# A change to a kernel

A Trainium2 kernel in raw Bass. Each change is traced through the code before it is run; then its result is given, and at the end why.

## The inputs

From the reference program:

~~~python
kernel_name = 'mk_prb_d2_jaxref_r8_d4d57d'
~~~

The reference program's inputs, by name, type and shape:

~~~text
L0_attn_X: float32 [8, 256, 128]
L0_attn_ln_g: float32 [128]
L0_attn_ln_b: float32 [128]
L0_attn_W_up1: float32 [256, 128]
L0_attn_conv_w: float32 [256, 1, 4]
L0_attn_conv_b: float32 [256]
L0_attn_W_ll: float32 [288, 256]
L0_attn_b_ll: float32 [288]
L0_attn_A_log: float32 [256, 16]
L0_attn_W_up2: float32 [256, 128]
L0_attn_W_down: float32 [128, 256]
L0_attn_b_down: float32 [128]
L0_ffn_Wr: float32 [128, 8]
L0_ffn_W1: float32 [8, 128, 512]
L0_ffn_b1: float32 [8, 512]
L0_ffn_W2: float32 [8, 512, 128]
L0_ffn_b2: float32 [8, 128]
L1_attn_Wq: float32 [8, 16, 16]
L1_attn_Wk: float32 [8, 16, 16]
L1_attn_Wv: float32 [8, 16, 16]
L1_attn_W1: float32 [128, 128]
L1_attn_W2: float32 [128, 128]
L1_attn_gn_w: float32 [128]
L1_attn_gn_b: float32 [128]
L1_ffn_Wr: float32 [128, 16]
L1_ffn_br: float32 [16]
L1_ffn_W1: float32 [16, 128, 512]
L1_ffn_b1: float32 [16, 512]
L1_ffn_W2: float32 [16, 512, 128]
L1_ffn_b2: float32 [16, 128]
~~~

## The kernel

This version passes the check below. Parts that the changes do not touch are left out, as marked.

~~~python
from contextlib import ExitStack
import concourse.bass as bass
from concourse import mybir
F32 = mybir.dt.float32
BF16 = mybir.dt.bfloat16
I32 = mybir.dt.int32
U32 = mybir.dt.uint32
ALU = mybir.AluOpType
ACT = mybir.ActivationFunctionType
AX = mybir.AxisListType
P = 128
NB, L = 8, 256
T = NB * L
NT = T // P
CH = 512
NC = T // CH
DI, N, K = 256, 16, 4
# ... lines 18 to 21 left out
E0, KTOP = 8, (T * 2) // 8
# ... lines 23 to 29 left out
SC = 384
EPS = 1e-5
# ... lines 32 to 38 stand in the diff
    def __call__(self, ins):
        ins.then_inc(self.sem, 1)
# ... lines 41 to 43 left out
    def more(self, ins):
        ins.then_inc(self.sem, 1)
        self.n = self.n + 1
        self.calls += 1
    def loop(self, i, per):
        self.start, self.per, self.calls = self.n, per, 0
        self.n = self.start + i * per
    def end(self, count):
        assert self.calls == self.per, self.calls
        self.n = self.start + count * self.per
def layer_pair(nc, x, cf, mask_d, bits_i, bits_f, cols, conv_t, w_up1, w_up2, w_ll, a_log, a_log_t, w_down,
               wr0, w1_0, w2_0, b2_0, wq, wk, wv, wg, wo, wr1, br1, w1_1, w2_1, b_1, out):
    ctx = ExitStack()
    with ctx:
# ... lines 58 to 64 left out
        xn = xnw[:, :, 0:P]
# ... lines 66 to 69 left out
        w2b = sb("w2b", [P, 2, HC, P])
        xm = sb("xm", [P, NH2, T])
        gate = sb("gate", [P, NH2, T])
        delta = sb("delta", [P, NH2, T])
        zbuf = sb("zbuf", [P, 4, 2, L])
        arena = sb("arena", [P, E1 * HID])
        abar = arena[:, 0:4096].rearrange("p (a b l) -> p a b l", a=8, b=2)
# ... lines 77 to 93 left out
        cfs = sb("cfs", [P, 129 + 128 + 128 + 128 + 1])
        iota_p = cfs[:, 385:513]
        iota_k = iota_p[:, 0:SLOTT]
        own_p = cfs[:, 513:514]
        bid = cfs[:, 0:129]
        ones_f = cfs[:, 129:257]
        iota_e = iota_p[:, 0:E1]
        onesb = sb("onesb", [P, P], BF16)
        ltri = sb("ltri", [P, P], BF16)
        selb = sb("selb", [P, N, P], BF16)
        NCOL = cols.shape[1]
        colv = sb("colv", [P, NCOL])
        nega = sb("nega", [P, NH2, N])
        inva = sb("inva", [P, NH2, N])
        invat = sb("invat", [N, DI])
# ... lines 109 to 120 left out
        bis = early[:, 0:3 * ROUNDS * E0].bitcast(I32).rearrange("p (r c e) -> p r c e", c=3, e=E0)
        bfs = early[:, 512:512 + 3 * ROUNDS * E0].rearrange("p (r c e) -> p r c e", c=3, e=E0)
        cmp3 = early[:, 1024:1024 + 3 * P // 2].bitcast(BF16).rearrange("p (c t e) -> p c t e", c=3, e=E0)
        eqb = early[:, 1280:1280 + P // 2].bitcast(BF16).rearrange("p (t e) -> p t e", e=E0)
        cmpb = cmp3[:, 0, :, :]
        thr = sb("thr", [P, E0], I32)
        cand = sb("cand", [P, 3, E0], I32)
        inc = sb("inc", [P, 3, E0])
        gain = sb("gain", [P, E0], I32)
        cnt = sb("cnt", [P, 3, E0])
# ... lines 131 to 135 left out
        quot = early[:, 1664:1792].rearrange("p (t e) -> p t e", e=E0)
        four = early[:, 2048:2560].rearrange("p (m q) -> p m q", q=4)
        posi, quoi, modi = (early[:, 2560 + 128 * k:2688 + 128 * k].bitcast(I32) for k in range(3))
        chb = cmp3[:, 1, :, :]
        zf = zbuf[:, :, :, :].rearrange("p a b l -> p (a b l)")
        place = zf[:, 0:P].rearrange("p (t e) -> p t e", e=E0)
        tokp = zf[:, 128:640].bitcast(BF16).rearrange("p (t e q c) -> p t e q c", t=NT, e=E0, q=4)
# ... lines 143 to 145 left out
        exps = [zf[:, 1024 + CH * c:1024 + CH * (c + 1)] for c in (0, 1)] + [hb[:, CH * c:CH * (c + 1)] for c in range(2, 6)]
        logs, rests = ([arena[:, o + CH * c:o + CH * (c + 1)] for c in range(6)] for o in (4096, 0))
# ... lines 148 to 228 left out
        S = {n: sem(n) for n in names}
        block = ctx.enter_context(nc.Block())
        def expert_steps(stages):
            for s in range(AHEAD, E0 + 3):
                for lag, f in stages:
                    if 0 <= s - lag < E0:
# ... lines 235 to 241 stand in the diff
                for lag, f in stages:
                    k = t - lag
# ... lines 244 to 247 left out
            with eng.Fori(0, SLOTT // 8 - 1) as i:
# ... lines 249 to 256 left out
        def later(k, n):
            return not isinstance(k, int) or k >= n
        dve_at = {}
        @block.vector
        def _(dve):
# ... lines 262 to 265 left out
            def norm_stats(source, nth, q):
                for t in range(4 * q, 4 * q + 4):
                    link.more(V.bn_stats(bn[:, t, 0:6], source[:, t, :]))
                dve.wait_ge(S["dve_link"], link.n)
                for t in range(4 * q, 4 * q + 4):
                    link.more(V.bn_aggr(bn[:, t, 6:8], bn[:, t, 0:6]))
                dve.wait_ge(S["dve_link"], link.n)
                link(V.tensor_scalar(bn[:, 4 * q:4 * q + 4, 8], bn[:, 4 * q:4 * q + 4, 7], EPS, None, ALU.add))
                dve_at[nth, q] = link.n
            def normalize(dst, source, nth, q):
                dve.wait_ge(S["norm_root"], 4 * nth + q + 1)
                link(V.reciprocal(bn[:, 4 * q:4 * q + 4, 10], bn[:, 4 * q:4 * q + 4, 9]))
                for t in range(4 * q, 4 * q + 4):
                    link.more(V.tensor_scalar(dst[:, t, :], source[:, t, :], bn[:, t, 6:7], bn[:, t, 10:11],
                                              ALU.subtract, ALU.mult))
                dve.wait_ge(S["dve_link"], link.n)
                dve.sem_inc(S["norm_ready"], 1)
            def normalize_by(nth, q):
# ... lines 284 to 286 left out
                V.scalar_tensor_tensor(out=bn[:, t, 11], in0=bn[:, t, 6], scalar=-1.0, in1=bn[:, t, 10],
                                       op0=ALU.mult, op1=ALU.mult).then_inc(S["shift_ready"], 1)
# ... lines 289 to 295 stand in the diff
                elif part:
                    normalize(dst, source, nth, q)
# ... lines 298 to 301 left out
            dve.sem_inc(S["dve_done"], 2)
            def softmax_less_max(E, ready, count, ps, nth):
                s = sc[:, :, 0:E]
                dve.wait_ge(S[ready], count)
                link(V.tensor_reduce(sm[:, 0, :], ps, AX.X, ALU.max))
                link(V.tensor_tensor(s, ps, bc(sm[:, 0, :], E), ALU.subtract))
                dve_at[nth] = link.n
            def softmax_scale(E, nth):
                s = sc[:, :, 0:E]
                dve.wait_ge(S["sm_exp"], nth)
                link(V.tensor_reduce(sm[:, 1, :], s, AX.X, ALU.add))
# ... lines 313 to 318 stand in the diff
                return ap[:, None, :].broadcast_to([P, NT, E0])
            tot = bank[5][:, 0:P].rearrange("p (t e) -> p t e", t=NT)
# ... lines 321 to 349 stand in the diff
            dve.wait_ge(S["cnt_out"], ROUNDS + 2)
            tie_rank, posn = (bank[4][:, o:o + P].rearrange("p (t e) -> p t e", t=NT) for o in (0, P))
            link(V.tensor_tensor(taken, tie_rank, per_e(need[:, :]), ALU.is_lt))
            link(V.tensor_tensor(taken, taken, eqb[:, :, :], ALU.mult))
            link(V.tensor_tensor(chb, taken, cmpb, ALU.add))
            dve.sem_inc(S["cnt_in"], 1)
            link(V.tensor_tensor(gts[:, :, :], chb, s0, ALU.mult))
# ... lines 357 to 401 stand in the diff
                dve.wait_ge(S["crow_ready"], b * 4 + (n2 + 1) // 2) if n2 or later(b, 1) else None
                dve.wait_ge(S["ab_free"], b * 16 + (s + 9))
                for r in range(1 if n2 % 2 else 2):
                    n = 2 * n2 + r
                    m = V.scalar_tensor_tensor(out=zb[:, s % 8, r, :], in0=zb[:, s % 8, r, :], scalar=inva[:, h, n:n + 1],
                                               in1=c_bank(n2)[:, r * L:(r + 1) * L], op0=ALU.mult, op1=ALU.mult)
                m.then_inc(S["p_ready"], 1)
            def finish(b, par):
# ... lines 410 to 416 left out
                dve.sem_inc(S["y_free"], 1)
                V.tensor_tensor(yg[:, par, :, :], yg[:, par, :, :], gate[:, :, bass.ds(b * L, L)], ALU.mult).then_inc(S["yg_ready"], 1)
            iota_ps = bank[7][:, P:2 * P]
            def one_hot(e):
                V.tensor_tensor(hot[e], (iota_ps if e > 2 else iota_p)[:, None, :].broadcast_to([P, NT, P]),
                                place[:, :, e:e + 1].broadcast_to([P, NT, P]), ALU.is_equal).then_inc(S["hot_ready"], 1)
# ... lines 423 to 427 left out
            def main(b, par, last=False):
                for s in range(16):
# ... lines 430 to 436 left out
                    for r in range(2):
                        m = V.tensor_tensor_scan(zb[:, s % 8, r, :], dw_bank(par, s)[:, r * L:(r + 1) * L], abar[:, s % 8, r, :],
                                                 0.0, ALU.add, ALU.mult)
                    m.then_inc(S["ab_free"], 1)
                    if s >= 1:
# ... lines 442 to 453 stand in the diff
            main(0, 0)
            with dve.Fori(0, 3) as i:
                link.loop(i, 4)
                main(i * 2 + 1, 1)
                main(i * 2 + 2, 0)
            link.end(3)
            main(7, 1, True)
            mult(7, 15)
            finish(7, 1)
            dve.sem_inc(S["dve_done"], 1)
            link(V.tensor_copy(iota_ps, iota_p))
            one_hot(3)
            for q in range(4):
                dve.wait_ge(S["pe_done"], q + 2)
                t = acc[:, 4 * q:4 * q + 4, :].rearrange("p t d -> p (t d)")
                V.tensor_tensor(t, t, bank[YM_BANK[q]][:, :], ALU.add).then_inc(S["dve_done"], 1)
            def gated(e):
# ... lines 471 to 478 left out
                V.tensor_tensor(y, y, xg[e][:, :, P + e:P + e + 1].broadcast_to([P, 4, P]), ALU.mult).then_inc(S["ye_ready"], 1)
            def row_sum(e):
# ... lines 481 to 483 left out
                dve.wait_ge(S["dve_link"], link.n)
                dve.sem_inc(S["row_sum"], 1)
# ... lines 486 to 490 left out
            dve.sem_inc(S["layer0"], 1)
# ... lines 492 to 678 left out
        def _(sp):
# ... lines 680 to 757 left out
            def load(k, u):
                if not isinstance(k, int):
                    sp.wait_ge(S[f"y_row{u % 4}"], (k - u) * 4 - 16 + 16 * (u // 4))
                sp.dma_start(xs[:, u, :], xd[bass.ds(k * P, P), :]).then_inc(S[f"rows_at{u}"], 16)
# ... lines 762 to 779 left out
        def _(pe):
# ... lines 781 to 785 left out
            for q in range(5):
                if q < 4:
                    pe.wait_ge(S["norm_ready"], q + 1)
                    transpose_norm(q)
                if q:
                    pe.wait_ge(S["ps_free"], q)
                    if q == 1:
                        pe.wait_ge(S["ld_r"], 16)
                    for t in range(4 * q - 4, 4 * q):
# ... lines 795 to 808 stand in the diff
                          start=True, stop=True).then_inc(S["cnt_out"], 1)
            def count_ties(k):
                pe.wait_ge(S["cnt_in"], ROUNDS + 1 + k)
                if k == 0:
                    pe.matmul(bank[5][:, 0:P], onesb[:, :], cmpb, start=True, stop=True).then_inc(S["cnt_out"], 1)
                else:
                    of, o = (eqb[:, :, :], bank[4][:, 0:P]) if k == 1 else (chb, bank[4][:, P:2 * P])
                    pe.matmul(o[:, 0:P], ltri[:, :], of, start=True, stop=False, skip_group_check=True)
# ... lines 817 to 819 left out
                    m.then_inc(S["cnt_out"], 1)
# ... lines 821 to 835 left out
            def pro2(b, par):
                pe.wait_ge(S["pro_xe"], b + 1)
                pe.sem_inc(S["pe_past"], 1)
# ... lines 839 to 878 left out
            def c_rows(b, par, n2):
                if n2 > 1 or later(b, 1):
                    pe.wait_ge(S["p_ready"], b * 16 + 2 * n2)
                for r in range(2):
                    m = pe.matmul(c_bank(n2)[:, r * L:(r + 1) * L], selb[:, 2 * n2 + r, :], csp[:, par, :], start=True, stop=True)
                m.then_inc(S["cbc_ready"], 1)
            def main(b, par, more):
                first = isinstance(b, int) and b == 0
                for s in range(16):
# ... lines 888 to 893 stand in the diff
                    o = dw_bank(par, s)[:, :].rearrange("p (n t) -> p n t", n=2)
                    pe.matmul(o[:, :, 0:P + 1], xT[:, par, 0, h * P:(h + 1) * P], bd[:, par, 0, 2 * n2:2 * n2 + 2, :],
# ... lines 896 to 900 left out
                    if not more and s - YLAG >= Y_BOTH:
# ... lines 902 to 906 left out
                    if more:
# ... lines 908 to 912 left out
                            pro3(b + 1, 1 - par)
                    if s == 10 and not first:
# ... lines 915 to 922 stand in the diff
                    count_ties(0)
                    count_ties(1)
# ... lines 925 to 930 stand in the diff
                    if q < 2:
                        for k in range(K):
# ... lines 933 to 940 left out
                    if j == NC - 1 and q == 0:
                        pe.wait_ge(S["rows_x"], 16)
                        pe.wait_ge(S["sum_ready"], 1)
                        pe.wait_ge(S["sp_free"], 6)
# ... lines 945 to 947 left out
            def steps(j):
                pe.wait_ge(S["psd_free"], 4 * j + 6)
                for h in range(NH2):
                    c = 2 * j + h
                    o = bank[(6 if j < NC - 1 else 0) + h]
                    if 0 < j < NC - 1:
                        pe.wait_ge(S["sp_free"], c - 1)
                    for kh in range(NH2):
                        rank(14 * j + 10 + 2 * h + kh)
                        m = pe.matmul(o[:, :], wll[:, kh, h * P:(h + 1) * P], xm[:, kh, j * CH:(j + 1) * CH],
                                      start=(kh == 0), stop=(kh == NH2 - 1))
                    m.then_inc(S["sp_ps"], 1)
            pe.wait_ge(S["ld_late"], 5 * 16)
            for j in range(NC):
# ... lines 962 to 968 stand in the diff
            main(0, 0, True)
            with pe.Fori(0, 3) as i:
# ... lines 971 to 1036 left out
                down0(e - 1)
            down0(E0 - 1)
# ... lines 1039 to 1047 stand in the diff
                    for b in range(2 * q - 2, 2 * q):
                        pe.wait_ge(S["ps_free"], 8 + q)
# ... lines 1050 to 1059 left out
            def project(b):
# ... lines 1061 to 1064 left out
                pe.sem_inc(S["pe_past"], 1)
# ... lines 1066 to 1209 left out
            def down(k, u):
# ... lines 1211 to 1215 left out
                pe.sem_inc(S["pe_past"], 1)
# ... lines 1217 to 1231 left out
        def _(act):
            link = Chain(act, S["act_link"])
            def norm_root(nth, q):
                act.wait_ge(S["dve_link"], dve_at[nth, q])
                nc.scalar.activation(bn[:, 4 * q:4 * q + 4, 9], bn[:, 4 * q:4 * q + 4, 8], ACT.Sqrt).then_inc(S["norm_root"], 1)
            def turned_out(q, first):
                act.wait_ge(S["ps_ready"], first + q + 1)
                nc.scalar.activation(xnT[:, q * CH:(q + 1) * CH], bank[q][:, :], ACT.Copy).then_inc(S["ps_free"], 1)
            def turned2_out(q):
                act.wait_ge(S["ps_ready"], 4 + q + 1)
                nc.scalar.activation(z2p[:, 2 * q:2 * q + 2, K - 1:K - 1 + L], bank[Z2_BANK[q]][:, :].rearrange("p (b l) -> p b l", b=2),
                                     ACT.Identity, scale=colv[:, C_LNG:C_LNG + 1], bias=colv[:, C_LNB:C_LNB + 1]
                                     ).then_inc(S["ps_free"], 1)
            def second_norm(q):
                act.wait_ge(S["shift_ready"], q + 1)
                for t in range(4 * q, 4 * q + 4):
                    m = nc.scalar.activation(z2[:, t, :], xn[:, t, :], ACT.Identity, scale=bn[:, t, 10:11], bias=bn[:, t, 11:12])
                m.then_inc(S["norm2_ready"], 1)
            z2 = hbuf[:, 0, :, :].rearrange("p c (q d) -> p (c q) d", d=P)
            for q in range(4):
# ... lines 1252 to 1280 stand in the diff
                    act.wait_ge(S["dw_ready"], b * 16 - 16)
                    act.wait_ge(S["cb_ready"], b - 1)
                    act.wait_ge(S["cbc_ready"], b * 8 - 8)
                nc.scalar.activation(xT[:, par, :, :].rearrange("p c d -> p (c d)"), bank[6][:, :], ACT.Copy).then_inc(S["ee"], 1)
# ... lines 1285 to 1289 left out
                nc.scalar.activation(csp[0:N, par, :], ccur[:, par, :], ACT.Copy).then_inc(S["pro_xe"], 1)
                act.wait_ge(S["pro_xe"], b + 1)
                act.sem_inc(S["csp_hi"], 1)
# ... lines 1293 to 1298 left out
            def pro_b2(b, par):
                act.wait_ge(S["csp_r"], b + 1)
                nc.scalar.activation(csp[32:32 + N, par, :], cres[:, 0, :], ACT.Copy).then_inc(S["csp_mid"], 1)
            def pro_b3(b, par):
                act.wait_ge(S["csp_r2"], b + 1)
                nc.scalar.activation(csp[64:64 + N, par, :], cres[:, 1, :], ACT.Copy).then_inc(S["csp_lo"], 1)
# ... lines 1305 to 1311 left out
            def scaled_row(b, k):
# ... lines 1313 to 1315 left out
                for h in range(NH2):
                    m = nc.scalar.activation(crow[:, k, h, :], c_bank(2 * k + 1)[:, L:2 * L], ACT.Copy,
                                             scale=inva[:, h, 4 * k + 3:4 * k + 4])
                m.then_inc(S["crow_ready"], 1)
            def down_a(b, par):
                act.wait_ge(S["dn_ready"], b + 3)
                act.sem_inc(S["act_past"], 1)
                nc.scalar.activation(ymt[:, bass.ds(b * L, L)], bank[6][:, 0:L], ACT.Identity,
                                     bias=colv[:, C_DN:C_DN + 1]).then_inc(S["dn_evac"], 1)
            def main(b, par, more):
                for s in range(16):
                    n2, h = s // 2, s % 2
                    act.wait_ge(S["ab_free"], b * 16 + s + 1)
                    act.sem_inc(S["act_past"], 1)
                    for r in range(2):
                        n = 2 * n2 + r
                        m = nc.scalar.activation(abar[:, s % 8, r, :], delta[:, h, bass.ds(b * L, L)], ACT.Exp,
                                                 scale=negs[:, h, n:n + 1])
# ... lines 1334 to 1342 left out
                    if more:
                        if s == 5:
                            pro_a(b + 1, 1 - par)
                        if s == 10:
                            pro_b(b + 1, 1 - par)
# ... lines 1348 to 1358 stand in the diff
            negs = nega
            def logarithms(cs):
                for c in cs:
                    act.wait_ge(S["exp_r"], c + 1)
                    nc.scalar.activation(logs[c], exps[c], ACT.Ln, bias=1.0).then_inc(S["ln_r"], 1)
            def size_parts(j):
                for h in range(NH2):
                    c = 2 * j + h
                    o = bank[(6 if j < NC - 1 else 0) + h][:, :]
                    act.wait_ge(S["sp_ps"], c + 1)
                    nc.scalar.activation(exps[c], o, ACT.Abs, bias=colv[:, C_BD + h:C_BD + h + 1]).then_inc(S["abs_r"], 1)
                    nc.scalar.activation(delta[:, h, j * CH:(j + 1) * CH], o, ACT.Relu, bias=colv[:, C_BD + h:C_BD + h + 1]
                                         ).then_inc(S["sp_free"], 1)
            def size_exps(j):
                for c in (2 * j, 2 * j + 1):
                    act.wait_ge(S["abs_r"], c + 1)
                    nc.scalar.activation(exps[c], exps[c], ACT.Exp, scale=-1.0).then_inc(S["exp_r"], 1)
            for j in range(NC):
                for q in range(4):
                    h = q % 2
                    act.wait_ge(S["psd_ready"], j * 4 + q + 1)
                    if q < 2:
                        nc.scalar.activation(xm[:, h, j * CH:(j + 1) * CH], bank[q][:, :], ACT.Silu,
                                             bias=colv[:, C_CB + h:C_CB + h + 1]).then_inc(S["psd_free"], 1)
                    else:
                        nc.scalar.activation(gate[:, h, j * CH:(j + 1) * CH], bank[q][:, :], ACT.Silu).then_inc(S["psd_free"], 1)
                    if j == NC - 1 and q == 0:
# ... lines 1386 to 1397 stand in the diff
            act.wait_ge(S["dve_link"], dve_at["delta"])
            main(0, 0, True)
            act.wait_ge(S["dve_link"], dve_at["steps"])
            main(1, 1, True)
            with act.Fori(0, 2) as i:
# ... lines 1403 to 1417 left out
            def rows_out(e):
                act.wait_ge(S["xg_ps"], e + 1)
                if e > 1:
                    act.wait_ge(S["u_ready"], (e - 1) * HC)
                nc.scalar.activation(xgT[:, e % 2, :], bank[6][:, :], ACT.Copy).then_inc(S["xg_sb"], 1)
# ... lines 1423 to 1429 stand in the diff
            norm_root(2, 0)
            norm_root(2, 1)
# ... lines 1432 to 1447 left out
            for b in range(NB):
                if b == 3:
                    act.wait_ge(S["dve_link"], dve_at["smax1"])
                    nc.scalar.activation(sc[:, :, :], sc[:, :, :], ACT.Exp).then_inc(S["sm_exp"], 1)
# ... lines 1452 to 1454 left out
                nc.scalar.activation(ktok[:, b, :], bank[KV_BANK[b]][:, 0:P], ACT.Copy).then_inc(S["kv_sb"], 1)
            def qk_out(b, par):
# ... lines 1457 to 1459 left out
                act.sem_inc(S["act_past"], 1)
# ... lines 1461 to 1464 left out
            def values_out(b, par):
                if later(b, 2):
                    act.wait_ge(S["r_ps"], b - 1)
                act.sem_inc(S["act_past"], 1)
# ... lines 1469 to 1471 left out
            def ret_out(b, par):
                act.wait_ge(S["r_ps"], b + 1)
                act.sem_inc(S["act_past"], 1)
                nc.scalar.activation(retT[:, bass.ds(b * L, L)], bank[6 + par][:, 0:L], ACT.Copy).then_inc(S["r_free"], 1)
# ... lines 1476 to 1519 left out
            def rstd_out(q):
                act.wait_ge(S["rstd_t"], q + 1)
                nc.scalar.activation(retT[:, q * CH:(q + 1) * CH], bank[R_BANK[q]][:, :], ACT.Copy).then_inc(S["rstd_sb"], 1)
# ... lines 1523 to 1533 left out
            def x_out(k, u):
# ... lines 1535 to 1537 left out
                nc.scalar.activation(xsT[:, u % 2, :], bank[4 + u % 2][:, 0:P], ACT.Copy).then_inc(S["xT_sb"], 1)
# ... lines 1539 to 1549 left out
        def _(pool):
            link = Chain(pool, S["pool_link"])
            for name, n in (("psd_free", 4), ("ab_free", 8), ("p_ready", 2), ("y_free", 1), ("p_free", 8), ("dn_evac", 1), ("dn_ready", 2),
                            ):
                pool.sem_inc(S[name], n)
# ... lines 1555 to 1559 left out
            for k in range(K):
                m = nc.gpsimd.tensor_tensor(wconv[:, k, :], wup1, convb[:, k, :], ALU.mult)
            m.then_inc(S["wconv_ready"], 1)
            nc.gpsimd.dma_start(xd.rearrange("(p k) d -> p k d", p=P), blank[:, None, 0:ROW1].broadcast_to([P, SLOTT, ROW1])
                                ).then_inc(S["scattered"], 16)
            pool.wait_ge(S["ld_c"], 32)
# ... lines 1566 to 1571 stand in the diff
                    pool.wait_ge(S["pro_x"], b - 1)
                pool.sem_inc(S["pool_past"], 1)
                nc.gpsimd.tensor_copy(xcur[:, par, :, :], xm[:, :, bass.ds(b * L, L)]).then_inc(S["xcur_ready"], 1)
            def pro_c(b, par):
# ... lines 1576 to 1578 left out
                nc.gpsimd.tensor_tensor(cres[:, 0, :], ccur[:, par, :], csp[0:N, par, :], ALU.subtract).then_inc(S["csp_r"], 1)
                if not (isinstance(b, int) and b == 0):
                    pool.wait_ge(S["m_ready"], b)
                nc.gpsimd.tensor_tensor(cb[:, par, :], ccur[:, par, :], bcur[:, par, :], ALU.mult).then_inc(S["cb_ready"], 1)
            def pro_m(b, par):
                pool.wait_ge(S["csp_mid"], b + 1)
                pool.sem_inc(S["pool_past"], 1)
                nc.gpsimd.tensor_copy(cmid[:, :], cres[:, 0, :]).then_inc(S["pool_link"], 1)
                pool.wait_ge(S["pool_link"], b + link.n + 1)
                nc.gpsimd.tensor_tensor(cres[:, 1, :], cres[:, 0, :], cmid[:, :], ALU.subtract).then_inc(S["csp_r2"], 1)
# ... lines 1589 to 1606 left out
            def main(b, par, more):
                for s in range(16):
# ... lines 1609 to 1616 left out
                    if not both:
                        nc.gpsimd.tensor_tensor(zb[:, s % 8, 0, :], zb[:, s % 8, 0, :], zb[:, s % 8, 1, :], ALU.add
                                                ).then_inc(S["q_ready"], 1)
                    if more:
                        if s == 3:
                            pro_c(b + 1, 1 - par)
                        if s == 5:
# ... lines 1624 to 1629 stand in the diff
                        k = (5, 7, 8, 9, 11, 12, 13, 15).index(s)
                        gather(k // 4, k % 4)
                    if s in (1, 3, 5):
                        pro_bd(b, par, 5 + s // 2)
# ... lines 1634 to 1641 stand in the diff
            pro_x(0, 0)
            pro_x(1, 1)
            for c in range(6):
                less_rest(c)
# ... lines 1646 to 1648 left out
            for n2 in range(2):
                pro_bd(0, 0, n2)
# ... lines 1651 to 1656 stand in the diff
                main(i * 2 + 2, 0, True)
            main(5, 1, True)
# ... lines 1659 to 1686 left out
            pool.sem_inc(S["wsel_ready"], 1)
# ... lines 1688 to 1713 left out
def kernel(**inputs):
# ... lines 1715 to 1725 left out
    for part in range(3):
# ... lines 1727 to 1770 left out
    ins = {k: nc.dram_tensor(f"in_{k}", v.shape, mybir.dt.from_np(v.dtype), kind="ExternalInput").ap()
# ... lines 1772 to 1776 left out
~~~

## The check

Each version is built for the chip and then run in the instruction-level simulator with its race detector on. The run must end, and the outputs must be finite and agree with the reference within bounds. A version can fail by a data race, a semaphore race, a deadlock, NaN or inf, wrong values, a read of memory that it has not written, or a refusal by the build. The simulator fills memory that was never written with NaN and refuses most reads of bytes that still belong to an earlier tile.

## Change 1, to the kernel above

~~~diff
--- before.py
+++ after.py
@@ -32,7 +32,7 @@
 ROW1 = P + 2
 ROW = P + E0
 PB = HID + P
-ROUNDS = 16
+ROUNDS = 15
 class Chain:
     def __init__(self, eng, sem):
         self.eng, self.sem, self.n, self.calls = eng, sem, 0, 0
@@ -235,7 +235,7 @@
                         f(s - lag)
         C_BANK, R_BANK = (5, 4, 0, 1), (3, 6, 7, 2)
         YM_BANK = (2, 3, 4, 5)
-        Z2_BANK = (4, 5, 6, 1)
+        Z2_BANK = (4, 6, 7, 4)
         KV_BANK = (4, 5, 6, 7, 0, 1, 2, 3)
         def slot_steps(eng, stages):
             def step(t, u):
@@ -289,7 +289,7 @@
             z2 = hbuf[:, 0, :, :].rearrange("p c (q d) -> p (c q) d", d=P)
             norms = {0: (xn, acc), 1: (z2, xn)}
             for nth, q, part in ((0, 0, 0), (0, 1, 0), (0, 0, 1), (0, 2, 0), (0, 1, 1), (0, 3, 0), (0, 2, 1), (1, 0, 0),
-                                 (0, 3, 1), (1, 1, 0), (1, 0, 1), (1, 2, 0), (1, 1, 1), (1, 3, 0), (1, 2, 1), (1, 3, 1)):
+                                 (0, 3, 1), (1, 1, 0), (1, 0, 1), (1, 2, 0), (1, 1, 1), (1, 3, 0), (1, 2, 1)):
                 dst, source = norms[nth]
                 if part and nth:
                     normalize_by(nth, q)
@@ -313,6 +313,7 @@
                 link(V.reciprocal(sm[:, 2, :], sm[:, 1, :]))
                 link(V.tensor_tensor(s, s, bc(sm[:, 2, :], E), ALU.mult))
             softmax_less_max(E0, "pe_done", 1, bank[7][:, 0:P].rearrange("p (t e) -> p t e", t=NT), "smax0")
+            normalize(z2, xn, 1, 3)
             softmax_scale(E0, 1)
             s0 = sc[:, :, 0:E0]
             def per_e(ap):
@@ -321,29 +322,41 @@
             tot3 = bank[5][:, 0:3 * P].rearrange("p (c t e) -> p c t e", c=3, t=NT)
             link(V.memset(thr[:, :], 0))
             dve.wait_ge(S["ld_s"], 32)
-            with dve.Fori(0, ROUNDS // 4) as j:
-                link.loop(j, 24)
-                for r in range(4):
-                    i = j * 4 + r
-                    link(V.tensor_tensor(cand[:, :, :], thr[:, None, :].broadcast_to([P, 3, E0]),
-                                         bis[:, bass.ds(i, 1), :, :].rearrange("p a c e -> p (a c) e"), ALU.bitwise_or))
-                    link(V.tensor_tensor(cmp3[:, :, :, :], s0[:, None, :, :].broadcast_to([P, 3, NT, E0]),
-                                         cand[:, :, None, :].bitcast(F32).broadcast_to([P, 3, NT, E0]), ALU.is_ge))
-                    dve.sem_inc(S["cnt_in"], 1)
-                    dve.wait_ge(S["cnt_out"], i + 1)
-                    link(V.tensor_reduce(cnt[:, :, :], tot3.rearrange("p c t e -> p c e t"), AX.X, ALU.add))
-                    link(V.scalar_tensor_tensor(out=inc[:, :, :], in0=cnt[:, :, :], scalar=float(KTOP),
-                                                in1=bfs[:, bass.ds(i, 1), 0, :].broadcast_to([P, 3, E0]),
-                                                op0=ALU.is_ge, op1=ALU.mult))
-                    with nc.allow_low_precision(reason="sums of at most three equal powers of two are exact"):
-                        link(V.tensor_reduce(gain[:, :], inc[:, :, :].rearrange("p c e -> p e c"), AX.X, ALU.add))
-                    link(V.tensor_tensor(thr[:, :], thr[:, :], gain[:, :], ALU.bitwise_or))
-            link.end(ROUNDS // 4)
+            def part(c):
+                return delta[:, c % 2, c // 2 * CH:(c // 2 + 1) * CH]
+            def add_log(c):
+                dve.wait_ge(S["rest_ready"], c + 1)
+                dve.wait_ge(S["ln_r"], c + 1)
+                link.more(V.tensor_tensor(part(c), part(c), logs[c], ALU.add))
+            def search_round(i, c=None):
+                link(V.tensor_tensor(cand[:, :, :], thr[:, None, :].broadcast_to([P, 3, E0]),
+                                     bis[:, bass.ds(i, 1), :, :].rearrange("p a c e -> p (a c) e"), ALU.bitwise_or))
+                link(V.tensor_tensor(cmp3[:, :, :, :], s0[:, None, :, :].broadcast_to([P, 3, NT, E0]),
+                                     cand[:, :, None, :].bitcast(F32).broadcast_to([P, 3, NT, E0]), ALU.is_ge))
+                dve.sem_inc(S["cnt_in"], 1)
+                if c is not None:
+                    add_log(c)
+                dve.wait_ge(S["cnt_out"], i + 1)
+                link(V.tensor_reduce(cnt[:, :, :], tot3.rearrange("p c t e -> p c e t"), AX.X, ALU.add))
+                link(V.scalar_tensor_tensor(out=inc[:, :, :], in0=cnt[:, :, :], scalar=float(KTOP),
+                                            in1=bfs[:, bass.ds(i, 1), 0, :].broadcast_to([P, 3, E0]),
+                                            op0=ALU.is_ge, op1=ALU.mult))
+                with nc.allow_low_precision(reason="sums of at most three equal powers of two are exact"):
+                    link(V.tensor_reduce(gain[:, :], inc[:, :, :].rearrange("p c e -> p e c"), AX.X, ALU.add))
+                link(V.tensor_tensor(thr[:, :], thr[:, :], gain[:, :], ALU.bitwise_or))
+            with dve.Fori(0, 3) as j:
+                link.loop(j, 18)
+                for r in range(3):
+                    search_round(j * 3 + r)
+            link.end(3)
+            for i in range(9, ROUNDS):
+                search_round(i, i - 11 if i > 10 else None)
             thf = thr[:, :].bitcast(F32)
             link(V.tensor_tensor(cmpb, s0, per_e(thf), ALU.is_gt))
             dve.sem_inc(S["cnt_in"], 1)
             link(V.tensor_tensor(eqb[:, :, :], s0, per_e(thf), ALU.is_equal))
             dve.sem_inc(S["cnt_in"], 1)
+            add_log(4)
             dve.wait_ge(S["cnt_out"], ROUNDS + 1)
             link(V.tensor_reduce(cnt[:, 0, :], tot.rearrange("p t e -> p e t"), AX.X, ALU.add))
             link(V.tensor_scalar(need[:, :], cnt[:, 0, :], -1.0, float(KTOP), ALU.mult, ALU.add))
@@ -357,45 +370,32 @@
             dve.sem_inc(S["gates_ready"], 1)
             dve.wait_ge(S["rows_x"], 16)
             dve.wait_ge(S["sum_ready"], 1)
-            dve_at["search"] = link.n
-            def part(c):
-                return delta[:, c % 2, c // 2 * CH:(c // 2 + 1) * CH]
-            def add_log(c):
-                if c < 6:
-                    dve.wait_ge(S["rest_ready"], c + 1)
-                dve.wait_ge(S["ln_r"], c + 1)
-                link.more(V.tensor_tensor(part(c), part(c), logs[c], ALU.add))
-            for c in range(2):
-                add_log(c)
+            add_log(5)
             dve_at["delta"] = link.n
             flat = "p t e -> p (t e)"
             dve.wait_ge(S["cnt_out"], ROUNDS + 3)
             link(V.tensor_copy(posi, posn.rearrange(flat)))
             dve_at["place"] = link.n
-            link(V.tensor_scalar(quoi, posi, 7, None, ALU.logical_shift_right))
-            link(V.tensor_scalar(modi, posi, P - 1, None, ALU.bitwise_and))
-            link(V.tensor_copy(quot.rearrange(flat), quoi))
-            link(V.tensor_copy(place.rearrange(flat), modi))
-            link(V.tensor_tensor(four, iota_p[:, None, 0:4].broadcast_to([P, P, 4]),
-                                 quot.rearrange(flat)[:, :, None].broadcast_to([P, P, 4]), ALU.is_equal))
-            link(V.tensor_tensor(four, four, chb.rearrange(flat)[:, :, None].broadcast_to([P, P, 4]), ALU.mult))
-            link(V.scalar_tensor_tensor(out=tokp[:, :, :, :, 0].rearrange("p t e q -> p t (e q)"),
-                                        in0=four.rearrange("p (t e) q -> p t (e q)", t=NT), scalar=1.0,
-                                        in1=iota_e[:, :, None].broadcast_to([P, NT, 4 * E0]), op0=ALU.mult, op1=ALU.mult))
-            link(V.tensor_scalar(tokp[:, :, :, :, 1].rearrange("p t e q -> p (t e q)"), four.rearrange("p m q -> p (m q)"), own_p, float(NT), ALU.mult, ALU.mult))
             dve.wait_ge(S["act_link"], 9)
-            def last_steps(k):
-                for c in (6, 7):
-                    if k == 0:
-                        dve.wait_ge(S["exp_r"], c + 1)
-                        link.more(V.tensor_scalar(rests[c], exps[c], 1.0, -1.0, ALU.add, ALU.add))
-                    elif k == 1:
-                        link.more(V.tensor_tensor(rests[c], rests[c], exps[c], ALU.subtract))
-                    elif k == 2:
-                        dve.wait_ge(S["sp_free"], c + 1)
-                        link.more(V.tensor_tensor(part(c), part(c), rests[c], ALU.subtract))
-                    else:
-                        add_log(c)
+            def places(k):
+                if k == 0:
+                    link.more(V.tensor_scalar(quoi, posi, 7, None, ALU.logical_shift_right))
+                    link.more(V.tensor_scalar(modi, posi, P - 1, None, ALU.bitwise_and))
+                elif k == 1:
+                    link.more(V.tensor_copy(quot.rearrange(flat), quoi))
+                    link.more(V.tensor_copy(place.rearrange(flat), modi))
+                elif k == 2:
+                    link.more(V.tensor_tensor(four, iota_p[:, None, 0:4].broadcast_to([P, P, 4]),
+                                              quot.rearrange(flat)[:, :, None].broadcast_to([P, P, 4]), ALU.is_equal))
+                elif k == 3:
+                    link.more(V.tensor_tensor(four, four, chb.rearrange(flat)[:, :, None].broadcast_to([P, P, 4]), ALU.mult))
+                elif k == 4:
+                    link.more(V.scalar_tensor_tensor(out=tokp[:, :, :, :, 0].rearrange("p t e q -> p t (e q)"),
+                                                     in0=four.rearrange("p (t e) q -> p t (e q)", t=NT), scalar=1.0,
+                                                     in1=iota_e[:, :, None].broadcast_to([P, NT, 4 * E0]), op0=ALU.mult, op1=ALU.mult))
+                elif k == 5:
+                    link.more(V.tensor_scalar(tokp[:, :, :, :, 1].rearrange("p t e q -> p (t e q)"), four.rearrange("p m q -> p (m q)"),
+                                              own_p, float(NT), ALU.mult, ALU.mult))
             def mult(b, s):
                 n2, h = s // 2, s % 2
                 dve.wait_ge(S["cbc_ready"], b * 8 + n2 + 1)
@@ -442,12 +442,12 @@
                         mult(b, s - 1)
                     elif later(b, 1):
                         mult(b - 1, 15)
-                    if not later(b, 1) and s < 12:
+                    if not later(b, 1) and s < 6:
                         dve.wait_ge(S["dve_link"], link.n)
-                        if s < 4:
-                            add_log(2 + s)
-                        elif s >= 8:
-                            last_steps(s - 8)
+                        places(s)
+                        dve_at["tok"] = link.n
+                    if not later(b, 1) and s in (9, 10):
+                        add_log(s - 3)
                         dve_at["steps"] = link.n
                     if s == 4 and later(b, 1):
                         finish(b - 1, 1 - par)
@@ -795,14 +795,21 @@
                         m = pe.matmul(bank[7][:, t * E0:(t + 1) * E0], xnT[:, t * P:(t + 1) * P], wr0s[:, :], start=True, stop=True)
             m.then_inc(S["pe_done"], 1)
             z2 = hbuf[:, 0, :, :].rearrange("p c (q d) -> p (c q) d", d=P)
-            for q in range(4):
-                pe.wait_ge(S["norm2_ready"], q + 1)
+            def turn_z2(q):
+                if q == 3:
+                    pe.wait_ge(S["norm_ready"], 5)
+                    pe.wait_ge(S["ps_free"], 5)
+                else:
+                    pe.wait_ge(S["norm2_ready"], q + 1)
+                if q == 2:
+                    pe.wait_ge(S["dve_link"], dve_at["smax0"])
                 for r in range(4):
                     m = pe.transpose(bank[Z2_BANK[q]][:, r * P:(r + 1) * P], z2[:, 4 * q + r, :], ident[:, :])
                 m.then_inc(S["ps_ready"], 1)
+            turn_z2(0)
+            turn_z2(1)
             pe.wait_ge(S["ld_w"], 6 * 16)
             pe.wait_ge(S["wconv_ready"], 1)
-            pe.wait_ge(S["ps_free"], 8)
             def count(i):
                 pe.wait_ge(S["cnt_in"], i + 1)
                 pe.matmul(bank[5][:, 0:3 * P], onesb[:, :], cmp3[:, :, :, :].rearrange("p c t e -> p (c t e)"),
@@ -888,6 +895,8 @@
                     n2, h = s // 2, s % 2
                     if s == 1:
                         pe.wait_ge(S["csp_lo"], b + 1)
+                    if first and s == 3:
+                        pe.wait_ge(S["dve_link"], dve_at["place"])
                     if h == 0:
                         pe.wait_ge(S["bd_ready"], b * 8 + n2 + 1)
                     pe.wait_ge(S["ab_free"], b * 16 + s + (7 if s < 2 and par == 0 else 6))
@@ -915,8 +924,10 @@
                         down(b - 1, 1 - par, not more)
                     if not more and s in (4, 5, 9):
                         compact((4, 5, 9).index(s))
-            COUNT_AT = (1, 4, 7, 10, 13, 16, 19, 23, 26, 29, 32, 35, 39, 42, 45, 48)
+            COUNT_AT = (4, 7, 10, 13, 16, 19, 23, 26, 29, 32, 36, 39, 42, 45, 48)
             def rank(g):
+                if g in (8, 9):
+                    turn_z2(g - 6)
                 if g in COUNT_AT:
                     count(COUNT_AT.index(g))
                 if g == 51:
@@ -925,6 +936,7 @@
                 if g == 54:
                     count_ties(2)
             def widen(j):
+                pe.wait_ge(S["ps_free"], 5 + j)
                 for q in range(4):
                     pe.wait_ge(S["psd_free"], j * 4 + q + 1)
                     h = q % 2
@@ -962,7 +974,6 @@
                 widen(j)
                 steps(j)
             pe.wait_ge(S["act_link"], 9)
-            pe.wait_ge(S["dve_link"], dve_at["place"])
             pro3(0, 0)
             pe.wait_ge(S["psd_free"], 4 * NC + 4)
             pe.wait_ge(S["sp_free"], 8)
@@ -1039,9 +1050,9 @@
             pe.wait_ge(S["ld_late"], 22 * 16)
             for q in range(5):
                 if q < 2:
-                    pe.wait_ge(S["norm2_ready"], 4 + q + 1)
+                    pe.wait_ge(S["norm2_ready"], 3 + q + 1)
                 elif q < 4:
-                    pe.wait_ge(S["norm_ready"], 4 + q - 1)
+                    pe.wait_ge(S["norm_ready"], 5 + q - 1)
                 if q < 4:
                     transpose_norm(q)
                 if q:
@@ -1252,29 +1263,28 @@
                 norm_root(0, q)
             for q in range(2):
                 turned_out(q, 0)
+            act.wait_ge(S["ld_c"], 32)
+            link.more(nc.scalar.activation(onesb[:, :], ones_f, ACT.Copy))
+            link.more(nc.scalar.activation(ltri[:, :], cfs[:, 257:385], ACT.Copy))
             for q in range(4):
                 norm_root(1, q)
                 if q < 2:
                     turned_out(q + 2, 0)
-                if q:
+                if q in (1, 2):
                     second_norm(q - 1)
-            second_norm(3)
-            act.wait_ge(S["ld_c"], 32)
-            link.more(nc.scalar.activation(onesb[:, :], ones_f, ACT.Copy))
-            link(nc.scalar.activation(ltri[:, :], cfs[:, 257:385], ACT.Copy))
+            turned2_out(0)
             act.wait_ge(S["dve_link"], dve_at["smax0"])
             nc.scalar.activation(sc[:, :, 0:E0], sc[:, :, 0:E0], ACT.Exp).then_inc(S["sm_exp"], 1)
-            for q in range(4):
+            second_norm(2)
+            for q in range(1, 4):
                 turned2_out(q)
             act.wait_ge(S["ld_late"], 5 * 16)
             link.more(nc.scalar.activation(inva[:, :, :], nega[:, :, :], ACT.Exp, scale=-1.0))
-            link.more(nc.scalar.activation(invat[:, :], invat[:, :], ACT.Exp, scale=-1.0))
-            link(nc.scalar.activation(selb[:, :, :].rearrange("p n m -> p (n m)"),
-                                      abar[:, 0:4, :, :].rearrange("p a b l -> p (a b l)"), ACT.Copy))
+            link(nc.scalar.activation(invat[:, :], invat[:, :], ACT.Exp, scale=-1.0))
             link.more(nc.scalar.activation(nega[:, :, :], nega[:, :, :], ACT.Exp))
             link.more(nc.scalar.activation(inva[:, :, :], inva[:, :, :], ACT.Copy, scale=-1.0))
             link(nc.scalar.activation(invat[:, :], invat[:, :], ACT.Copy, scale=-1.0))
-            link(nc.scalar.activation(nega[:, :, :], nega[:, :, :], ACT.Copy, scale=-1.0))
+            link.more(nc.scalar.activation(nega[:, :, :], nega[:, :, :], ACT.Copy, scale=-1.0))
             def pro_a(b, par):
                 act.wait_ge(S["pro_x"], b + 1)
                 if not (isinstance(b, int) and b < 2):
@@ -1348,11 +1358,7 @@
                             pro_b2(b + 1, 1 - par)
                             pro_b3(b + 1, 1 - par)
                     if not later(b, 1):
-                        if s == 0:
-                            size_parts(NC - 1)
                         if s == 1:
-                            size_exps(NC - 1)
-                            pro_b3(0, 0)
                             pro_c(0, 0)
                         if s == 7:
                             logarithms((6, 7))
@@ -1386,12 +1392,18 @@
                         pro_a(0, 0)
                     if j == NC - 1 and q == 1:
                         pro_b(0, 0)
-                if j < NC - 1:
-                    size_parts(j)
-                    size_exps(j)
-                if j == NC - 2:
-                    logarithms(range(6))
-            pro_b2(0, 0)
+                if j == 0:
+                    link(nc.scalar.activation(selb[:, :, :].rearrange("p n m -> p (n m)"),
+                                              abar[:, 0:4, :, :].rearrange("p a b l -> p (a b l)"), ACT.Copy))
+                if j == NC - 1:
+                    pro_b2(0, 0)
+                size_parts(j)
+                size_exps(j)
+                if j == 1:
+                    logarithms(range(4))
+                if j == 2:
+                    logarithms((4, 5))
+            pro_b3(0, 0)
             act.wait_ge(S["rest_ready"], 6)
             act.wait_ge(S["ln_r"], 6)
             act.wait_ge(S["act_link"], link.n)
@@ -1423,7 +1435,7 @@
             rows_out(0)
             expert_steps(((2, gelus), (1, rows_out)))
             def third_norm(q):
-                act.wait_ge(S["shift_ready"], 4 + q + 1)
+                act.wait_ge(S["shift_ready"], 3 + q + 1)
                 for t in range(4 * q, 4 * q + 4):
                     m = nc.scalar.activation(xn[:, t, :], acc[:, t, :], ACT.Identity, scale=bn[:, t, 10:11], bias=bn[:, t, 11:12])
                 m.then_inc(S["norm2_ready"], 1)
@@ -1566,6 +1578,7 @@
             link(nc.gpsimd.tensor_tensor(parity[:, :], colv[:, C_HEAD:C_HEAD + 4], colv[:, C_HEAD + 4:C_HEAD + 8], ALU.add))
             nc.gpsimd.tensor_tensor(parity[:, 0:2], parity[:, 0:2], parity[:, 2:4], ALU.add).then_inc(S["parity_ready"], 1)
             pool.wait_ge(S["norm_ready"], 4)
+            pool.wait_ge(S["cnt_in"], 1)
             nc.gpsimd.tensor_tensor(acc[:, :, :], acc[:, :, :], xn[:, :, :], ALU.add).then_inc(S["sum_ready"], 1)
             def pro_x(b, par):
                 if not (isinstance(b, int) and b < 2):
@@ -1624,6 +1637,8 @@
                             pro_m(b + 1, 1 - par)
                         if s == 8 and not (isinstance(b, int) and b == 6):
                             pro_x(b + 2, par)
+                        if s == 7 and not later(b, 1):
+                            pool.wait_ge(S["dve_link"], dve_at["tok"])
                         if s >= 7 and s % 2:
                             pro_bd(b + 1, 1 - par, (s - 7) // 2)
                     elif s in (5, 7, 8, 9, 11, 12, 13, 15):
@@ -1634,8 +1649,11 @@
             def less_rest(c):
                 part = delta[:, c % 2, c // 2 * CH:(c // 2 + 1) * CH]
                 pool.wait_ge(S["exp_r"], c + 1)
-                link(nc.gpsimd.tensor_scalar(rests[c], exps[c], 1.0, -1.0, ALU.add, ALU.add))
-                link(nc.gpsimd.tensor_tensor(rests[c], rests[c], exps[c], ALU.subtract))
+                past = 1 if c > 5 else 0
+                link.more(nc.gpsimd.tensor_scalar(rests[c], exps[c], 1.0, -1.0, ALU.add, ALU.add))
+                pool.wait_ge(S["pool_link"], link.n + past)
+                link.more(nc.gpsimd.tensor_tensor(rests[c], rests[c], exps[c], ALU.subtract))
+                pool.wait_ge(S["pool_link"], link.n + past)
                 pool.wait_ge(S["sp_free"], c + 1)
                 nc.gpsimd.tensor_tensor(part, part, rests[c], ALU.subtract).then_inc(S["rest_ready"], 1)
             pool.wait_ge(S["psd_free"], 4 + 2)
@@ -1651,6 +1669,8 @@
             pro_m(0, 0)
             for n2 in range(2, 5):
                 pro_bd(0, 0, n2)
+            for c in (6, 7):
+                less_rest(c)
             main(0, 0, True)
             with pool.Fori(0, 2) as i:
                 main(i * 2 + 1, 1, True)
~~~

### Trace

1. Hunks in order.
- `ROUNDS` goes 16 to 15: sizes of `bis`/`bfs`, `cnt_in`/`cnt_out` targets.
- `Z2_BANK` becomes `(4, 6, 7, 4)`.
- The DVE norm list loses `(1, 3, 1)`; `normalize(z2, xn, 1, 3)` follows `smax0`.
- The search becomes 3 looped trips of 3 rounds plus six static rounds; `add_log(0..5)` moves into and after it; `dve_at["search"]` goes.
- `places(0..5)` run in `main(0)` at s<6, `add_log(6,7)` at s=9,10.
- PE: `turn_z2`, `COUNT_AT`, `ps_free` per chunk; the `place` wait moves to s=3.
- Third norm: `norm2_ready`, `norm_ready` and `shift_ready` offsets.
- ACT: `onesb`/`ltri` earlier, `selb` at j=0, `size_parts(3)` in the loop, `pro_b2`/`pro_b3` earlier.
- Pool: `cnt_in` wait, `tok` wait, `less_rest(6,7)`.

2. Round counts. `Fori(0, 3)` with `j * 3 + r` gives 0..8; `range(9, ROUNDS)` gives 9..14. Each `search_round` has six `link` calls without `c`, so `link.loop(j, 18)` satisfies `assert self.calls == self.per`. `COUNT_AT` has 15 entries, the last 48. DVE then adds `cnt_in` 16 and 17 (cmpb, eqb) and 18 (chb), matching `ROUNDS+1+k` for k=0,1,2.

3. Do 15 rounds of two bits find the threshold? Softmax values are at most 1.0, bit pattern 0x3F800000, so bits 31 and 30 are zero and 30 bits suffice. A pair at bits 31:30 would even have broken the old search, since 0x80000000 is -0.0 and `is_ge` would hold everywhere. The host table is in left-out lines; the shown values need no sixteenth round.

4. Norm semaphores. `normalize_by` now runs for q=0..2, so `shift_ready` reaches 3 and `norm2_ready` 3. `normalize` raises `norm_ready` to 5. `turn_z2(3)` waits 5. The third norm uses `3 + q + 1` on both, and `5 + q - 1`, which is 6 at q=2. Consistent. `normalize(…,1,3)` waits `norm_root` 8, and ACT issues `norm_root(1, 3)` in its loop, needing only the `(1, 3, 0)` stats, which remain.

5. Banks of the z2 turn. q=0 uses bank 4, q=1 bank 6. q=2 uses bank 7, which holds router logits: `pe.wait_ge(S["dve_link"], dve_at["smax0"])` covers both DVE reads. q=3 reuses bank 4 after `ps_free` 5, which is `turned2_out(0)` after four `turned_out`. `steps(0)` writes banks 6 and 7 with no `ps_free` 6 or 7: is that open? It waits `psd_free` 6; pool supplies 4, so two Silu must have run, and ACT issues those after `turned2_out(1..3)`. ACT is strict FIFO by the Trainium skill's PSUM page, so those evacuations precede. Bank 4 ties at g=51 come after `widen(3)`, whose `ps_free` wait is 8.

6. Deadlock at the start? PE does turns 0 and 1, then `widen(0)` with `ps_free` 5. ACT does `second_norm(0,1)`, `turned2_out(0)`, the exp and `second_norm(2)`, then waits `ps_ready` 6, 7, 8. PE reaches g=4 and g=7, counts 0 and 1, needing DVE rounds, which need only `sm_exp` 1 and loads. At g=8,9 it turns 2 and 3. The four supplied `psd_free` carry all q of j=0. No cycle.

7. The `add_log` waits. Round 11 raises `cnt_in` before `add_log(0)` waits `ln_r` 1. Reaching round 11 needs count 10 at g=36, in `widen(2)`, so `steps(1)` (g=24..27) has issued and ACT can do `logarithms(range(4))`. Rounds 12..14 use c=1..3, covered by those logs. `add_log(4)` needs logs (4,5) at j=2, whose `steps(2)` ends at g=41; PE is already at g=48 or beyond. `rest_ready` follows `exp_r` through pool, whose new `cnt_in` 1 wait is met by round 0. Progress holds.

8. End of the ACT loop. `pro_b2(0,0)` waits `csp_r` 1 from pool's `pro_c`, which must follow `less_rest(5)`; that needs `exp_r` 6, issued at j=2. Pool `pro_m` waits `csp_mid` from `pro_b2`; `pro_b3` waits `csp_r2`; `less_rest(6,7)` waits `exp_r` 7, 8 from `size_exps(3)` before `pro_b3`. Acyclic. The `pro_c` call itself is in left-out lines.

9. Pool link. `pro_m(0,0)` raises `pool_link` outside the chain, so after it the semaphore is `link.n + 1`; `past = 1` for c=6,7 matches. `pro_m(1)` waits `b + link.n + 1`, with four more calls counted on both sides. Good.

10. `act_link`: onesb, ltri, inva, invat, nega, inva, invat, nega, selb make nine, so the waits for 9 keep their meaning. `onesb` no longer has a wait before the exp, but PE reads it only through `cnt_in`, after `sm_exp`, a later ACT instruction on the FIFO queue. `selb` reads arena 0:2048; `rests[0]` writes there only after `exp_r` 1, issued after `link(selb)`.

11. Scan section. ACT reaches s=7 for `logarithms((6, 7))` with the eight supplied `ab_free`; DVE waits at s=9, so no cycle. `dve_at["steps"]` ends at s=10 and guards ACT `main(1)`. `places` at s=0..5 each begin with a wait on `link.n`; pool waits `tok` at s=7 before its first `pro_bd(1, 1, …)`.

12. Remaining unseen aliases. Storage for `exps`, `rests` and `logs` 6 and 7, plus `dw_bank`, `c_bank` and what shares `early`, stands in left-out lines. For the `place` wait at s=3, bank 4 must be first touched at s=3 or later; bank 5's last DVE read precedes `chb`, hence `count_ties(2)`. A left-out user of `dve_at["search"]` would stop the build, but none is printed. For `rests[6]`, `exp_r` 7 follows g=55, past `count_ties(2)`, so `add_log(0..4)` precede it; only `add_log(5)` could overlap.

13. Weighing: semaphore counts, bank turnover and waiting order all close on printed lines. The riskiest new access is `turn_z2(2)` writing bank 7, closed by the `dve_at["smax0"]` wait; the residual risk is a race through the unseen bank map or aliases. The forecast is a pass.

Verdict before the run: it passes the check (chance of passing: 72 in 100).

### Result

The version passed the check.

## Why change 1 passed

A near version failed with a data race:

~~~text
RaceCondition: Single-core race (core 0)
READ(w2b) without proper synchronization with prior op WRITE(w2b) which is Pool instruction #52, but this READ is only synchronized with Pool instructions through #44.
Prior Instruction I-7042 :  PL TensorScalarPtr wait:S[exp_r]>=7 out=[dt.float32@w2b_set:[[1024, 128], [1, 512]]] in=[dt.float32@w1b_set:[[1024, 128], [1, 512]], 1, -1] op0=AluOpType.add reverse0=False op1=AluOpType.add reverse1=False apply_transpose=False is_tensor_scalar_addr=False is_scalar_tensor_tensor=False is_tensor_tensor_scan=False negate_second_output=False  update:S[pool_link]++1
[cut]
~~~

From that version to this one:

~~~diff
--- before.py
+++ after.py
@@ -1650,6 +1650,9 @@
                 part = delta[:, c % 2, c // 2 * CH:(c // 2 + 1) * CH]
                 pool.wait_ge(S["exp_r"], c + 1)
-                link(nc.gpsimd.tensor_scalar(rests[c], exps[c], 1.0, -1.0, ALU.add, ALU.add))
-                link(nc.gpsimd.tensor_tensor(rests[c], rests[c], exps[c], ALU.subtract))
+                past = 1 if c > 5 else 0
+                link.more(nc.gpsimd.tensor_scalar(rests[c], exps[c], 1.0, -1.0, ALU.add, ALU.add))
+                pool.wait_ge(S["pool_link"], link.n + past)
+                link.more(nc.gpsimd.tensor_tensor(rests[c], rests[c], exps[c], ALU.subtract))
+                pool.wait_ge(S["pool_link"], link.n + past)
                 pool.wait_ge(S["sp_free"], c + 1)
                 nc.gpsimd.tensor_tensor(part, part, rests[c], ALU.subtract).then_inc(S["rest_ready"], 1)
~~~

The riskiest place is `less_rest(6)`. `pro_m(0, 0)` does `.then_inc(S["pool_link"], 1)` without passing through the chain, so from there the semaphore runs one ahead of `link.n`. In this version `for c in (6, 7): less_rest(c)` comes after `pro_m(0, 0)`. A plain wait for `link.n` would then be met by the earlier increments alone.

The line that keeps it right is `past = 1 if c > 5 else 0`, with `pool.wait_ge(S["pool_link"], link.n + past)` after each of the two operations.

The near version used plain `link(...)` there. Its message names the write: a Pool TensorScalarPtr with `S[exp_r]>=7`, adding 1 and -1, which is `rests[6]` in `w2b_set`. The READ was synchronized only through Pool #44, while the write is #52. The reader is cut off; it is likely the following subtract of `exps[6]`.

The lines also stand in the passing kernel, but there `less_rest` ran only for `range(6)`, ahead of `pro_m`, and DVE did chunks 6 and 7 in `last_steps`.

The deciding rule, that a wait must count every increment of its semaphore that comes before the one it waits for, those made outside the chain included, comes from the code and the message. The Trainium skill warns of a Pool read of what a different Q7 core wrote; whether this near fault would harm a chip is not run.

The trace in hindsight. The forecast was right. Step 9 decided it: `pro_m` raises `pool_link` outside the chain, and `past = 1` matches. That extra increment is exactly what the near version's waits did not count.

Recounted: 15 entries in `COUNT_AT`, nine increments before `act_link` 9, `ps_free` 8 at `widen(3)`, `norm_ready` 6 for the third norm at q=2. One detail in step 5 is off: `steps(3)` ranks 52 to 55, so the ties at g=51 fall inside `widen(3)`, not after it; they still follow its `ps_free` 8 wait at the top, so the conclusion stands. 

Step 13 ranked `turn_z2(2)` on bank 7 as riskiest, while the near run broke at the `pool_link` count. Steps 3, 8 and 12 leaned on left-out lines: the host table, the `pro_c` call, and the bank map and aliases. The pass settles those doubts for the simulator, the `rests[6]` overlap with `add_log(5)` included; the message places `rests[6]` in `w2b_set`.

To carry over. When chained work is moved after an instruction that raises the chain's semaphore outside the chain, recount every later wait with that extra increment; a wait left at the chain's own count can be met before its own instruction completes.
